# A change to a kernel

A Trainium2 kernel in raw Bass. Each change is traced through the code before it is run; then its result is given, and at the end why.

## The inputs

The reference program's inputs, by name, type and shape:

~~~text
x: float32 [8, 64, 1024]
ctx_2048: float32 [8, 1601, 1024]
mask_BxSx4224_bf0: bool [8, 64, 2112]
L0_xattn_wq: float32 [1024, 1024]
L0_xattn_wk: float32 [1024, 1024]
L0_xattn_wv: float32 [1024, 1024]
L0_xattn_wo: float32 [1024, 1024]
L0_attn_w_qkv: float32 [3072, 1024]
L0_attn_w_out: float32 [1024, 1024]
L0_ffn_Wg: float32 [8, 1024, 1024]
L0_ffn_Wu: float32 [8, 1024, 1024]
L0_ffn_Wd: float32 [8, 1024, 1024]
L0_ffn_Wr: float32 [1024, 8]
L0_ffn_temperature: float32 [1]
~~~

## The kernel

This version passes the check below. Parts that the changes do not touch are left out, as marked.

~~~python
import concourse.bass as bass
from concourse import mybir
from contextlib import ExitStack
F32 = mybir.dt.float32
F32R = mybir.dt.float32r
BF16 = mybir.dt.bfloat16
I32 = mybir.dt.int32
ALU = mybir.AluOpType
ACT = mybir.ActivationFunctionType
AX = mybir.AxisListType
P = 128
B, QL, D, KV = 8, 64, 1024, 1601
C = D // P
TOK = B * QL
TT = TOK // P
H, DH = 16, 64
NE, F = 8, 1024
HALF = 512
# ... lines 19 to 21 left out
KFULL = 3 * HALF
# ... lines 23 to 42 left out
CAP = 256
NT = CAP // P
ITEMS = 2 * NE
assert NT * P == CAP and 2 * CAP == TOK
ROPE = 3 * DH
LIST = 5
ROUTE = CAP + NE + NE * NE + 3 * TT
SCALE = 1.0 / 32.0
HEAD_SCALE = 0.125
CENTER = 0.36787944117144233
LOWER = 0.21231792754821915
UPPER = 0.5
def released():
    silent, table = 0, []
    def unit(sem, value):
        nonlocal silent
        if sem is None:
# ... lines 60 to 91 left out
class Steps:
    def __init__(self, engine, sem):
        self.engine, self.sem, self.n, self.k, self.i, self.per = engine, sem, 0, 0, 0, 0
    def done(self, ins):
        ins.then_inc(self.sem, 1)
        self.k += 1
    def wait(self):
        self.engine.wait_ge(self.sem, self.n + self.k + self.per * self.i)
# ... lines 100 to 104 left out
def perceiver_block(nc, x_d, ctx_d, keys_d, tail_d, w_d, wr_d, temp_d, ident_d, rope_d, route_d, count_d, out_d):
    with ExitStack() as ctx:
        def sb(name, shape, dt=F32):
            return ctx.enter_context(nc.sbuf_tensor(name, shape, dt))
        def sem(name):
            return ctx.enter_context(nc.semaphore(name))
# ... lines 111 to 114 left out
        ps = ctx.enter_context(nc.psum_tensor("ps", [P, 8, HALF], F32))
# ... lines 116 to 130 left out
        small = sb("small", [P, 15, TT * NE])
        item_w = sb("item_w", [P, TT, ITEMS])
        item_slot = sb("item_slot", [P, TT, ITEMS])
        meta = sb("meta", [P, 1 + NE], I32)
# ... lines 135 to 150 left out
        dve_step = sem("dve_step")
# ... lines 152 to 183 left out
        hp_ready = sem("hp_ready")
        hpt_ready = sem("hpt_ready")
        hpt_evac = sem("hpt_evac")
        ho_ready = sem("ho_ready")
        ho_hi = sem("ho_hi")
        ho_split = sem("ho_split")
        wr_hi_done = sem("wr_hi_done")
        wr_split = sem("wr_split")
        logits_ready = sem("logits_ready")
        z_ready = sem("z_ready")
        ez_ready = sem("ez_ready")
        dist_ready = sem("dist_ready")
        edist_ready = sem("edist_ready")
        silu_done = sem("silu_done")
        rope_loaded = sem("rope_loaded")
        route_loaded = sem("route_loaded")
# ... lines 200 to 206 stand in the diff
        list_summed = sem("list_summed")
        list_ready = sem("list_ready")
        target_ready = sem("target_ready")
        gathered = [sem(f"gathered{n}") for n in range(NT)]
        rows_turned = sem("rows_turned")
        xg_hi = sem("xg_hi")
        xg_done = sem("xg_done")
        gu_ready = sem("gu_ready")
        h_split = sem("h_split")
        y_ready = sem("y_ready")
        y_done = sem("y_done")
        scattered = sem("scattered")
        pool_passed = sem("pool_passed")
        meta_ready = sem("meta_ready")
        with ExitStack() as phase:
# ... lines 222 to 229 left out
            cols = pb("cols", [QL, 4, 2])
            mx, nb, sums, rinv = (cols[:, j, :] for j in range(4))
# ... lines 232 to 234 left out
            temp = small[:, 14, 31:32]
# ... lines 236 to 243 left out
            hmx, hsum, hinv = (heads[:, j, :] for j in range(3))
            rope_a, rope_b = sc[:, 0, :].rearrange("p (s n) -> p s n", s=2), sc[:, 1, :].rearrange("p (s n) -> p s n", s=2)
            xn2 = sc[:, :, :]
        with ExitStack() as phase:
            with ExitStack() as early:
                def eb(name, shape, dt=F32):
                    return early.enter_context(nc.sbuf_tensor(name, shape, dt))
                rows = eb("rows", [P, NT, D])
                y = eb("y", [P, NT, D])
                sel = eb("sel", [P, TT, CAP], BF16)
                token_w = eb("token_w", [P, TT, ITEMS, LIST], BF16)
                item_list = eb("item_list", [P, TT, LIST], BF16)
                listed = eb("listed", [P, NT, LIST])
                slot_token = eb("slot_token", [P, NT])
                slot_w = eb("slot_w", [P, NT])
# ... lines 259 to 269 stand in the diff
            earlier_expert = route_c[:, CAP + NE:CAP + NE + NE * NE]
            token_id, token_p, token_t = (route_c[:, CAP + NE + NE * NE + j * TT:CAP + NE + NE * NE + (j + 1) * TT]
                                          for j in range(3))
        silu = xq[:, TT * D:TT * D + 2 * CAP].rearrange("p (s n) -> p s n", s=2)
        xg = act_hi
        def xn_rows(n, t):
            if n == 2 and t >= 2:
                return qkt[:, :, :].rearrange("p (s c) n -> p s (c n)", s=2)[:, t - 2, :]
            return (xn1 if n == 0 else xn2)[:, t % 2, :]
        v = x
        free = released()
        release = {"gu_ready": gu_ready, "y_ready": y_ready, "out_ready": out_ready, "unit_used": unit_used,
                   "s_ready": s_ready, "o_ready": o_ready}
        assert len(free) == U_FFN + NE * PER_EXPERT
        block = ctx.enter_context(nc.Block())
        @block.sync
        def _(sp):
            def load(k, src, per=0, i=0, dst=None):
                if k >= RING:
                    sp.wait_ge(lo_done, k - RING + 1 + per * i)
                sp.dma_start(raw[:, k % RING, :] if dst is None else dst, src).then_inc(landed[k % RING], 16)
            def load_keys(k, b, per=0, i=0, first=False):
# ... lines 292 to 295 left out
                if first:
# ... lines 297 to 317 left out
            load_keys(U_KEYS0, 0, first=True)
# ... lines 319 to 330 left out
            sp.wait_ge(meta_ready, 1)
            more = sp.value_load(meta[0:1, 0:1], min_val=0, max_val=NE)
            with sp.If(more > 0):
                with sp.Fori(0, more) as j:
                    e = sp.value_load(meta[0:1, bass.ds(j + 1, 1)], min_val=0, max_val=NE - 1)
# ... lines 336 to 338 left out
        def _(pool):
# ... lines 340 to 360 left out
            pool.dma_start(count_c[:, :], count_d).then_inc(count_loaded, 16)
# ... lines 362 to 365 left out
            def gather(e):
                pool.wait_ge(list_ready, e + 1)
                pool.sem_inc(pool_passed, 1)
                pool.wait_ge(x_norm_stored, 16 * TT)
                for n in range(NT):
                    pool.indirect_dma_start(rows[:, n, :], None, x_norm_d,
                                            bass.IndirectOffsetOnAxis(ap=source[:, n:n + 1], axis=0))\
                        .then_inc(gathered[n], 16)
            def scatter(e):
                for g in range(2):
                    for n in range(NT):
# ... lines 377 to 379 left out
                        pool.indirect_dma_start(out_d.rearrange("t (g d) -> (t g) d", g=2),
                                                bass.IndirectOffsetOnAxis(ap=target[:, g, n:n + 1], axis=0),
                                                y[:, n, g * HALF:(g + 1) * HALF], None, compute_op=ALU.add)\
                            .then_inc(scattered, 16)
            gather(0)
            for e in range(NE):
                if e + 1 < NE:
                    gather(e + 1)
                scatter(e)
            pool.wait_ge(scattered, 64 * NE + 16)
            pool.wait_ge(meta_ready, 1)
            more = pool.value_load(meta[0:1, 0:1], min_val=0, max_val=NE)
            with pool.If(more > 0):
                with pool.Fori(0, more) as j:
                    gather(j + NE)
                    scatter(j + NE)
# ... lines 396 to 401 stand in the diff
        TQ_BANK, S_BANK, HO_BANK = 2, 6, 4
        P_BANK = (6, 6, 2, 6)
        KEY_LAST, VALUE_LAST = "keys", "values"
        def part(buf, k, kind):
            if kind == KEY_LAST:
                return buf[:, k % RING, 0:C * (KTAIL + QL)]
            if kind == VALUE_LAST:
                return buf[0:KREM, k % RING, :]
            return buf[:, k % RING, :]
        def kind_of(pos):
            return {6: KEY_LAST, 13: VALUE_LAST}.get(pos % PER_BATCH)
        @block.scalar
        def _(act):
            def split(k, per=0, i=0, kind=None, used=None):
                act.wait_ge(landed[k % RING], 16 * (per // RING) * i + 16 * (k // RING + 1))
# ... lines 417 to 472 left out
            def step(s, i=0, loop=False, nxt=True):
                per = 2 * PER_BATCH if loop else 0
                k0 = U_KEYS0 + 7 + PER_BATCH * s
                for pos in range(0 if nxt else 7, PER_BATCH):
# ... lines 477 to 487 left out
                    if pos == (4 if nxt else 7):
                        if not nxt:
                            ot_hi(s - 1, s - 1)
                        for h, (a, e) in enumerate(((0, 8), (8, NCH))):
# ... lines 492 to 553 left out
            act.activation(small[:, 14, 30:31], eps[:, :], ACT.Exp)
# ... lines 555 to 586 left out
            act.activation(small[:, 14, 29:30], eps[:, :], ACT.Exp).then_inc(y_done, 1)
            act.wait_ge(z_ready, 1)
            act.activation(small[:, 1, :], small[:, 0, :], ACT.Exp, scale=-1.0).then_inc(ez_ready, 1)
            act.wait_ge(dist_ready, 1)
            act.activation(small[:, 5, :], small[:, 4, :], ACT.Exp, scale=-1.0 / 0.1).then_inc(edist_ready, 1)
            act.activation(small[:, 6, :], small[:, 4, :], ACT.Exp, scale=-1.0 / 0.3).then_inc(edist_ready, 1)
            def turned_hi(e):
                for b in range(4):
                    act.wait_ge(rows_turned, 4 * e + (b + 1))
                    act.activation(xg[:, 2 * b:2 * b + 2, 0:CAP],
                                   ps[:, TURN_BANK + b, :].rearrange("p (c n) -> p c n", c=2),
                                   ACT.Copy).then_inc(xg_hi, 1)
            def item(e, u0, first, more):
                if first:
# ... lines 601 to 603 left out
                for k in range(PER_EXPERT):
                    if more or k + AHEAD < PER_EXPERT:
                        split(u0 + k + AHEAD, PER_EXPERT, e, used=(gu_ready, 8 * e + 1) if k == 0 else None)
                    if k < 8:
                        act.wait_ge(gu_ready, 8 * e + (k + 1))
                        act.activation(silu[:, k % 2, :], ps[:, k % 2, 0:CAP], ACT.Silu).then_inc(silu_done, 1)
                    if k == 7 and more:
                        turned_hi(e + 1)
                    if k in (9, 11):
                        g = (k - 9) // 2
                        act.wait_ge(target_ready, e + 1)
                        for n in range(NT):
# ... lines 616 to 622 left out
            act.wait_ge(meta_ready, 1)
            more = act.value_load(meta[0:1, 0:1], min_val=0, max_val=NE)
            with act.If(more > 0):
                with act.Fori(0, more) as j:
                    item(j + NE, U_FFN, True, False)
        @block.vector
        def _(dve):
            steps = Steps(dve, dve_step)
            def split(k, per=0, i=0, kind=None):
                dve.wait_ge(hi_done, k + 1 + per * i)
                dve.tensor_tensor(part(lo, k, kind), part(raw, k, kind), part(hi, k, kind),
                                  ALU.subtract).then_inc(lo_done, 1)
            def moments(t):
                for h in range(2):
                    steps.done(dve.bn_stats(stats[:, t, h, :], x[:, t, h * HALF:(h + 1) * HALF]))
                steps.wait()
                dve.bn_aggr(mv[:, t, :], stats[:, t, :, :].rearrange("p h n -> p (h n)")).then_inc(stats_ready, 1)
            def normalise(n, t):
                dve.wait_ge(std_ready, TT * n + t + 1)
                steps.done(dve.reciprocal(rstd[:, t:t + 1], std[:, t:t + 1]))
                steps.wait()
                if t >= 2 and n < 2:
                    dve.wait_ge(ln_turned, 2 * TT * n + 2 * (t - 2) + 2)
                dve.tensor_scalar(xn_rows(n, t), x[:, t, :], mv[:, t, 0:1], rstd[:, t:t + 1],
                                  ALU.subtract, ALU.mult).then_inc(xn_ready, 1)
            def transposed_lo(n, t):
                for h in range(2):
                    j = 2 * t + h
                    to = (slice(None), slice(4 * h, 4 * h + 4), slice(t * P, (t + 1) * P))
                    dve.wait_ge(ln_hi, 2 * TT * n + j + 1)
                    dve.tensor_tensor(act_lo[to], ps[:, LN_BANK + j % 4, :].rearrange("p (c n) -> p c n", c=4),
                                      act_hi[to], ALU.subtract).then_inc(ln_lo, 1)
# ... lines 655 to 667 left out
            dve.tensor_tensor(wr_lo[:, :, :], wr_raw[:, :, :], wr_hi[:, :, :], ALU.subtract).then_inc(wr_split, 1)
# ... lines 669 to 691 left out
            def q_lo(s, b, i=0):
                dve.wait_ge(q_hi_done, s + 1 + 2 * i)
                dve.tensor_tensor(qs[:, s % 2, :, QL:P], q[:, b, :, :], qs[:, s % 2, :, 0:QL],
                                  ALU.subtract).then_inc(q_split, 1)
            def score_add(s, j, i=0):
                n = 4 * s + j
                w = HALF if j < 3 else KTAIL + QL
                at = j * HALF if j < 3 else KFULL - 1
# ... lines 700 to 702 left out
                dve.tensor_tensor(S[0:QL, s % 2, at:at + w], ps[0:QL, j, 0:w], lorow[:, j % 2, 0:w],
                                  ALU.add).then_inc(s_evac, 1)
            def row_max(s, i=0):
                dve.wait_ge(s_evac, 4 * s + 4 + 8 * i)
                steps.done(dve.tensor_reduce(mx[:, s % 2:s % 2 + 1], S[0:QL, s % 2, :], AX.X, ALU.max))
                steps.wait()
                dve.tensor_scalar(nb[:, s % 2:s % 2 + 1], mx[:, s % 2:s % 2 + 1], -SCALE, None,
                                  ALU.mult).then_inc(negmax_ready, 1)
            def ot_lo(s, b, i=0):
                dve.wait_ge(ot_hi_done, s + 1 + 2 * i)
                dve.tensor_tensor(act_lo[:, :, bass.ds(b * QL, QL)], ps[:, 6, :].rearrange("p (c n) -> p c n", c=C),
                                  act_hi[:, :, bass.ds(b * QL, QL)], ALU.subtract).then_inc(ot_split, 1)
            def step(s, i=0, loop=False, nxt=True):
                per = 2 * PER_BATCH if loop else 0
                k0 = U_KEYS0 + 7 + PER_BATCH * s
                for pos in range(0 if nxt else 7, PER_BATCH):
# ... lines 719 to 729 left out
                    if pos == (4 if nxt else 7):
                        if not nxt:
                            ot_lo(s - 1, s - 1)
                        for h, (a, e) in enumerate(((0, 8), (8, NCH))):
                            dve.wait_ge(pt_hi_done, 2 * s + h + 1 + 4 * i)
                            dve.tensor_tensor(pt[:, a:e, QL:P],
                                              ps[:, 4 + h, 0:(e - a) * QL].rearrange("p (k n) -> p k n", n=QL),
                                              pt[:, a:e, 0:QL], ALU.subtract).then_inc(pt_split, 1)
# ... lines 738 to 741 left out
                    if pos == 13:
                        dve.wait_ge(olo_ready, s + 1 + 2 * i)
                        dve.tensor_tensor(O[:, :], ps[0:QL, 6:8, :].rearrange("p a n -> p (a n)"), olo[:, :],
                                          ALU.add).then_inc(o_evac, 1)
                        steps.done(dve.reciprocal(rinv[:, s % 2:s % 2 + 1], sums[:, s % 2:s % 2 + 1]))
                        dve.wait_ge(o_evac, s + 1 + 2 * i)
                        steps.wait()
                        dve.tensor_scalar(O[:, :], O[:, :], rinv[:, s % 2:s % 2 + 1], None,
                                          ALU.mult).then_inc(o_norm, 1)
# ... lines 751 to 762 left out
            with dve.Fori(0, 3) as i:
                steps.loop(i, 4)
                step(1, i, True)
                step(2, i, True)
                steps.end(3)
# ... lines 768 to 770 left out
            def add(base, out, bank, g, t):
                dve.wait_ge(out_ready, out + g * TT + t + 1)
                to = x[:, t, g * HALF:(g + 1) * HALF]
                dve.tensor_tensor(to, ps[:, bank, :], to, ALU.add).then_inc(evacuated, 1)
            def add_and_norm(n, base, out, bank):
                for t in range(TT):
                    add(base, out, bank(t), 1, t)
# ... lines 778 to 784 left out
            for t in range(TT):
                add(O_WO, O_WO, t, 0, t)
# ... lines 787 to 791 left out
            cos8 = cos_t.unsqueeze(1).to_broadcast([P, 8, DH])
            sin4 = sin_t.rearrange("p (n w) -> p n w", w=2)
            def rope(g, t, i):
                n = 4 * g + t
                bank = 4 * g + t
# ... lines 797 to 799 left out
                steps.done(dve.tensor_tensor(a.rearrange("p (h d) -> p h d", d=DH),
                                             ps[:, bank, :].rearrange("p (h d) -> p h d", d=DH), cos8, ALU.mult))
                pw = ps[:, bank, :].rearrange("p (h n w) -> p h n w", n=DH // 2, w=2)
                bw = b.rearrange("p (h n w) -> p h n w", n=DH // 2, w=2)
                for w in range(2):
                    steps.done(dve.tensor_tensor(bw[:, :, :, w], pw[:, :, :, 1 - w],
                                                 sin4[:, :, w].unsqueeze(1).to_broadcast([P, 8, DH // 2]), ALU.mult))
                steps.wait()
                dve.tensor_tensor(qk[:, t, bass.ds(i * D + g * HALF, HALF)], a, b, ALU.add).then_inc(evacuated, 1)
# ... lines 809 to 816 left out
            def heads_scores(t):
                dve.wait_ge(hs_ready, t + 1)
                s3 = sc[:, t % 2, :].rearrange("p (h n) -> p h n", n=DH)
                dve.scalar_tensor_tensor(out=s3, in0=ps[:, S_BANK:S_BANK + 2, :].rearrange("p a (c n) -> p (a c) n", n=DH),
                                         scalar=HEAD_SCALE, in1=mask_t.unsqueeze(1).to_broadcast([P, H, DH]),
                                         op0=ALU.mult, op1=ALU.add).then_inc(hs_used, 1)
                dve.wait_ge(hs_used, t + 1)
                steps.done(dve.tensor_reduce(hmx, s3, AX.X, ALU.max))
                steps.wait()
                dve.tensor_tensor(s3, s3, hmx.unsqueeze(2).to_broadcast([P, H, DH]),
                                  ALU.subtract).then_inc(hs_shifted, 1)
            def heads_norm(t):
                s3 = sc[:, t % 2, :].rearrange("p (h n) -> p h n", n=DH)
                dve.wait_ge(hs_exp, t + 1)
                steps.done(dve.tensor_reduce(hsum, s3, AX.X, ALU.add))
                steps.wait()
                steps.done(dve.reciprocal(hinv, hsum))
                steps.wait()
                dve.tensor_tensor(s3, s3, hinv.unsqueeze(2).to_broadcast([P, H, DH]),
                                  ALU.mult).then_inc(hp_ready, 1)
            def heads_out(t):
                dve.wait_ge(ho_hi, t + 1)
                to = [a[:, :, t * P:(t + 1) * P].rearrange("p c (b n) -> p b c n", b=2) for a in (act_lo, act_hi)]
                dve.tensor_tensor(to[0], ps[:, HO_BANK:HO_BANK + 2, :].rearrange("p b (c n) -> p b c n", c=C), to[1],
                                  ALU.subtract).then_inc(ho_split, 1)
            def add_out(g, t):
                if g == 0:
                    dve.wait_ge(x_mid_loaded[t], 16)
                add(E_WOUT, O_WOUT, t % 2, g, t)
# ... lines 846 to 860 left out
            split(U_WOUT + 3)
            add_out(0, 1)
            heads_out(3)
            add_out(0, 2)
            add_out(0, 3)
            split(U_FFN)
            split(U_FFN + 1)
            add_and_norm(2, E_WOUT, O_WOUT, lambda t: t % 2)
            split(U_FFN + 2)
            def sm(j):
                return small[:, j, :]
            def sm3(j):
                return small[:, j, :].rearrange("p (t e) -> p t e", e=NE)
            def dep(ins):
                steps.done(ins)
# ... lines 876 to 997 stand in the diff
                    dve.tensor_tensor(xg[:, 2 * b:2 * b + 2, CAP:2 * CAP],
                                      ps[:, TURN_BANK + b, :].rearrange("p (c n) -> p c n", c=2),
                                      xg[:, 2 * b:2 * b + 2, 0:CAP], ALU.subtract).then_inc(xg_done, 1)
            def item(e, u0, first, more):
                if first:
                    for k in range(AHEAD):
                        split(u0 + k, PER_EXPERT, e)
                    build_list(e, bass.ds(e, 1))
                    take_list(e)
                    turned_lo(e)
                take_target(e)
                for k in range(PER_EXPERT):
                    if more or k + AHEAD < PER_EXPERT:
                        split(u0 + k + AHEAD, PER_EXPERT, e)
                    if k < 8:
                        dve.wait_ge(silu_done, 8 * e + (k + 1))
                        steps.done(dve.tensor_tensor(silu[:, k % 2, :], ps[:, k % 2, CAP:2 * CAP],
                                                     silu[:, k % 2, :], ALU.mult))
                        steps.wait()
                        steps.done(dve.tensor_copy(h_hi[:, k, :], silu[:, k % 2, :]))
                        steps.wait()
                        dve.tensor_tensor(h_lo[:, k, :], silu[:, k % 2, :], h_hi[:, k, :],
                                          ALU.subtract).then_inc(h_split, 1)
                    if k == 1 and more:
                        build_list(e + 1, bass.ds(e + 1, 1))
                    if k == 3 and more:
# ... lines 1024 to 1029 stand in the diff
                item(e, U_FFN, False, True)
                steps.end(NE - 1)
            item(NE - 1, U_FFN, False, False)
            more = dve.value_load(meta[0:1, 0:1], min_val=0, max_val=NE)
            with dve.If(more > 0):
                with dve.Fori(0, more) as j:
                    steps.loop(j, 22)
                    item(j + NE, U_FFN, True, False)
                    steps.end(0)
        @block.tensor
        def _(pe):
            def unit_ready(k, per=0, i=0):
                pe.wait_ge(lo_done, k + 1 + per * i)
            def three(out, a_hi, a_lo, b_hi, b_lo, first, last):
                pe.matmul(out, a_hi, b_hi, start=first, stop=False)
                pe.matmul(out, a_hi, b_lo, start=False, stop=False)
# ... lines 1046 to 1058 left out
            def stationary_unit(k, out, wait, per=0, i=0):
                unit_ready(k, per, i)
                for j in range(2):
                    wait(j)
                    for c in range(C):
                        at = slice(j * D + c * P, j * D + (c + 1) * P)
                        ins = three(ps[:, out(j), :], hi[:, k % RING, at], lo[:, k % RING, at],
                                    act_hi[:, c, :], act_lo[:, c, :], c == 0, c == C - 1)
                    yield ins
            def projection(u0, base, first_bank=4, per=0, i=0, out_per=0, before=lambda half, t: None):
                for g in range(2):
                    bank = (first_bank + 4 * g) % 8
                    for half in range(2):
# ... lines 1072 to 1074 left out
                        for t in range(TT):
# ... lines 1076 to 1079 left out
                            for c in range(4):
                                cc = 4 * half + c
                                rows = slice(t * P, (t + 1) * P)
                                cols = slice(c * HALF, (c + 1) * HALF)
                                ins = three(ps[:, bank + t, :], act_hi[:, cc, rows], act_lo[:, cc, rows],
                                            hi[:, k % RING, cols], lo[:, k % RING, cols], cc == 0, cc == C - 1)
# ... lines 1086 to 1089 left out
            def chunk(u0, out, g, t, bank):
                for half in range(2):
                    k = u0 + 2 * g + half
                    unit_ready(k)
                    for c in range(4):
                        cc = 4 * half + c
                        rows = slice(t * P, (t + 1) * P)
                        cols = slice(c * HALF, (c + 1) * HALF)
                        ins = three(ps[:, bank, :], act_hi[:, cc, rows], act_lo[:, cc, rows],
                                    hi[:, k % RING, cols], lo[:, k % RING, cols], cc == 0, cc == C - 1)
# ... lines 1100 to 1103 left out
            for k in range(2 * RING):
# ... lines 1105 to 1107 left out
                for j, ins in enumerate(stationary_unit(k, lambda j: (2 * k + j) % 4, bank_free)):
                    ins.then_inc(out_ready, 1)
            projection(U_V, O_V)
            def score_block(s, u, i=0, per=0):
# ... lines 1112 to 1123 left out
                for c in range(n):
                    cc = 4 * (u % 2) + c
                    for b, buf in enumerate((hi, lo)):
# ... lines 1127 to 1141 left out
            def step(s, i=0, loop=False, nxt=True):
# ... lines 1143 to 1163 left out
                for u in range(7):
# ... lines 1165 to 1173 left out
                    for j in range(2):
                        kc = 2 * u + j
                        n = P if kc < 12 else (KREM if kc == 12 else QL)
                        for h in range(2):
                            at = slice(j * D + h * HALF, j * D + (h + 1) * HALF)
                            for b, buf in enumerate((hi, lo)):
                                ins = pe.matmul(ps[:, 6 + h, :], pt[0:n, kc, :], buf[0:n, k % RING, at],
# ... lines 1181 to 1278 left out
            def logits(t):
                pe.wait_ge(ln_lo, 4 * TT + 2 * t + 2)
                rows = slice(t * P, (t + 1) * P)
# ... lines 1282 to 1309 left out
            heads_p(3)
            w_chunk(1)
            heads_o(3)
            w_chunk(2)
            w_chunk(3)
            pe.wait_ge(wr_split, 1)
            w_chunk(4)
            w_chunk(5)
            norm(2, 0)
            w_chunk(6)
            norm(2, 1)
            logits(0)
            w_chunk(7)
            norm(2, 2)
            logits(1)
# ... lines 1325 to 1342 stand in the diff
                    for t in range(TT):
                        ins = pe.matmul(ps[:, LIST_BANK, 8 * n:8 * n + LIST], sel[:, t, n * P:(n + 1) * P],
                                        item_list[:, t, :], start=(t == 0), stop=(t == TT - 1))
                ins.then_inc(list_summed, 1)
            def turn_rows(e):
                pe.wait_ge(list_ready, e + 1)
                for n in range(NT):
                    pe.wait_ge(gathered[n], 16 * e + 16)
                for b in range(4):
                    for c in range(2):
                        for n in range(NT):
                            ins = pe.transpose(ps[:, TURN_BANK + b, c * CAP + n * P:c * CAP + (n + 1) * P],
                                               rows[:, n, (2 * b + c) * P:(2 * b + c + 1) * P], ident)
                    ins.then_inc(rows_turned, 1)
            def item(e, u0, first, more):
                if first:
                    pe.wait_ge(y_done, 4 * e + 1)
                    list_item(e)
                    turn_rows(e)
                pe.wait_ge(xg_done, 4 * e + 4)
                for f in range(8):
# ... lines 1364 to 1367 left out
                    elif f == 0:
                        pe.wait_ge(routed, 1)
                    for j in range(2):
                        for c in range(C):
                            at = slice(j * D + c * P, j * D + (c + 1) * P)
                            ins = three(ps[:, f % 2, j * CAP:(j + 1) * CAP], hi[:, k % RING, at], lo[:, k % RING, at],
                                        xg[:, c, 0:CAP], xg[:, c, CAP:2 * CAP], c == 0, c == C - 1)
                    ins.then_inc(gu_ready, 1)
                    if f == 2 and more:
                        list_item(e + 1)
                if more:
                    pe.wait_ge(y_done, 4 * e + 1)
                    turn_rows(e + 1)
                for g in range(2):
                    for half in range(2):
                        k = u0 + 8 + 2 * g + half
                        if g == 0:
                            pe.wait_ge(h_split, 8 * e + 4 * (half + 1))
                        elif half == 0 and more:
                            pe.wait_ge(xg_done, 4 * e + 8)
                        if half == 0:
                            pe.wait_ge(y_done, 4 * e + 1)
                        unit_ready(k, PER_EXPERT, e)
                        for n in range(NT):
                            for c in range(4):
                                cc = 4 * half + c
                                rows_of = slice(n * P, (n + 1) * P)
                                cols = slice(c * HALF, (c + 1) * HALF)
                                ins = three(ps[:, Y_BANK[g] + n, :], h_hi[:, cc, rows_of], h_lo[:, cc, rows_of],
                                            hi[:, k % RING, cols], lo[:, k % RING, cols], cc == 0, cc == C - 1)
                            if half == 1:
# ... lines 1399 to 1405 stand in the diff
            item(NE - 1, U_FFN, False, False)
            pe.wait_ge(meta_ready, 1)
            more = pe.value_load(meta[0:1, 0:1], min_val=0, max_val=NE)
            with pe.If(more > 0):
                with pe.Fori(0, more) as j:
                    item(j + NE, U_FFN, True, False)
def kernel(**inputs):
    import numpy as np
    import concourse.bacc as _bacc
    from concourse.bass_utils import run_bass_kernel_spmd as _run
    g = {k: np.asarray(v) for k, v in inputs.items()}
    def stationary(w):
        return w.reshape(C, P, -1, P).transpose(2, 1, 0, 3).reshape(-1, P, D)
    def pairs(a, b):
        return np.stack([a, b], axis=2).reshape(-1, P, UNIT)
    def moving(w):
# ... lines 1422 to 1424 left out
    units = [pairs(wq[0::2], wq[1::2]), pairs(wk[0::2], wk[1::2]), moving(g["L0_xattn_wv"].T),
             moving(g["L0_xattn_wo"].T)]
    units += [moving(qkv[:, n].reshape(D, D).T) for n in (0, 2, 1)]
    units.append(moving(g["L0_attn_w_out"].T))
    for e in range(NE):
        units.append(pairs(stationary(g["L0_ffn_Wg"][e]), stationary(g["L0_ffn_Wu"][e])))
        units.append(moving(g["L0_ffn_Wd"][e]))
# ... lines 1432 to 1444 left out
    route[:, 0:CAP] = np.arange(CAP)
    route[:, CAP:CAP + NE] = np.arange(NE)
    at = CAP + NE + NE * NE
    route[:, CAP + NE:at] = (np.arange(NE)[None, :] < np.arange(NE)[:, None]).reshape(-1)
    route[:, at + TT:at + 2 * TT] = np.arange(P)[:, None]
    route[:, at + 2 * TT:at + 3 * TT] = P * np.arange(TT)[None, :]
    route[:, at:at + TT] = route[:, at + TT:at + 2 * TT] + route[:, at + 2 * TT:at + 3 * TT]
    count = np.ones((P, 2 * P), np.float32)
    count[:, 0:P] = np.arange(P)[:, None] < np.arange(P)[None, :]
    arrays = {
# ... lines 1455 to 1464 left out
        "count": count,
    }
    arrays = {k: np.ascontiguousarray(v) for k, v in arrays.items()}
    nc = _bacc.Bacc("TRN2", target_bir_lowering=False, num_devices=1)
    args = [nc.dram_tensor(k, v.shape, F32, kind="ExternalInput").ap() for k, v in arrays.items()]
# ... lines 1470 to 1473 left out
~~~

## The check

Each version is built for the chip and then run in the instruction-level simulator with its race detector on. The run must end, and the outputs must be finite and agree with the reference within bounds. A version can fail by a data race, a semaphore race, a deadlock, NaN or inf, wrong values, a read of memory that it has not written, or a refusal by the build. The simulator fills memory that was never written with NaN and refuses most reads of bytes that still belong to an earlier tile.

## Change 1, to the kernel above

~~~diff
--- before.py
+++ after.py
@@ -200,7 +200,8 @@
         count_loaded = sem("count_loaded")
         member_ready = sem("member_ready")
         rank_ready = sem("rank_ready")
-        counts_ready = sem("counts_ready")
+        matrices_ready = sem("matrices_ready")
+        index_summed = sem("index_summed")
         routed = sem("routed")
         x_norm_stored = sem("x_norm_stored")
         sel_built = sem("sel_built")
@@ -259,11 +260,14 @@
                 source = eb("source", [P, NT], I32)
                 target = eb("target", [P, 2, NT], I32)
                 target_w = eb("target_w", [P, NT])
+                count_b = eb("count_b", [P, 3, P], BF16)
+                member_b = eb("member_b", [P, TT * NE], BF16)
             pb("qk_space", [P, TT, 2 * D])
             h_hi = pb("h_hi", [P, C, CAP], F32R)
             h_lo = pb("h_lo", [P, C, CAP], F32R)
             count_c = pb("count_c", [P, 2 * P])
             earlier, ones = count_c[:, 0:P], count_c[:, P:2 * P]
+            earlier_b, later_b, ones_b = (count_b[:, j, :] for j in range(3))
             route_c = pb("route_c", [P, ROUTE])
             places = route_c[:, 0:CAP]
             expert_ids = route_c[:, CAP:CAP + NE]
@@ -396,6 +400,7 @@
                     pool.wait_ge(scattered, 64 * j + (64 * (NE + 1) + 16))
         TURN_BANK = 2
         LIST_BANK = 5
+        FIRST_BANK = 7
         Y_BANK = (6, 2)
         LN_BANK = 4
         LOGITS_BANK = 3
@@ -876,122 +881,127 @@
                 steps.wait()
             dve.wait_ge(route_loaded, 16)
             dve.wait_ge(temp_loaded, 16)
+            dve.wait_ge(count_loaded, 16)
+            dve.tensor_copy(earlier_b, earlier)
+            dve.tensor_tensor(later_b, ones, earlier, ALU.subtract)
+            dve.tensor_copy(ones_b, ones).then_inc(matrices_ready, 1)
+            for j, column in enumerate((token_p, token_t)):
+                steps.done(dve.tensor_copy(token_w[:, :, :, j], column.unsqueeze(2).to_broadcast([P, TT, ITEMS])))
             dep(dve.reciprocal(temp, temp))
             dve.wait_ge(logits_ready, 1)
             dve.tensor_scalar(sm(0), ps[:, LOGITS_BANK, 0:TT * NE], temp, None, ALU.mult).then_inc(z_ready, 1)
             dve.wait_ge(ez_ready, 1)
             dep(dve.tensor_scalar(sm(2), sm(1), 1.0, None, ALU.add))
             dep(dve.reciprocal(sm(3), sm(2)))
+            steps.done(dve.tensor_scalar(sm(8), sm(3), -1.0, CENTER, ALU.mult, ALU.add))
             dep(dve.tensor_scalar(sm(7), sm(3), LOWER, None, ALU.is_ge))
-            dep(dve.scalar_tensor_tensor(out=sm(7), in0=sm(3), scalar=UPPER, in1=sm(7),
-                                         op0=ALU.is_le, op1=ALU.mult))
-            dep(dve.tensor_scalar(sm(8), sm(3), -1.0, CENTER, ALU.mult, ALU.add))
-            dep(dve.tensor_scalar(sm(9), sm(3), CENTER, None, ALU.subtract))
-            dve.tensor_tensor(sm(4), sm(8), sm(9), ALU.max).then_inc(dist_ready, 1)
-            dve.wait_ge(edist_ready, 2)
-            dep(dve.tensor_tensor(sm(5), sm(5), sm(7), ALU.mult))
-            dep(dve.tensor_reduce(small[:, 10, 0:TT], sm3(5), AX.X, ALU.add))
-            dep(dve.tensor_scalar(small[:, 10, TT:2 * TT], small[:, 10, 0:TT], 1e-8, None, ALU.is_lt))
+            dve.scalar_tensor_tensor(out=sm(4), in0=sm(3), scalar=CENTER, in1=sm(8),
+                                     op0=ALU.subtract, op1=ALU.max).then_inc(dist_ready, 1)
+            dve.wait_ge(dist_ready, 1)
             larger, equal = (silu[:, j, :].rearrange("p (t e j) -> p t e j", e=NE, j=NE) for j in range(2))
-            other = sm3(6).unsqueeze(2).to_broadcast([P, TT, NE, NE])
-            own = sm3(6).unsqueeze(3).to_broadcast([P, TT, NE, NE])
-            steps.done(dve.tensor_tensor(larger, other, own, ALU.is_gt))
-            dep(dve.tensor_tensor(equal, other, own, ALU.is_ge))
+            other = sm3(4).unsqueeze(2).to_broadcast([P, TT, NE, NE])
+            own = sm3(4).unsqueeze(3).to_broadcast([P, TT, NE, NE])
+            steps.done(dve.tensor_tensor(equal, other, own, ALU.is_le))
+            steps.done(dve.tensor_tensor(larger, other, own, ALU.is_lt))
+            steps.wait()
+            steps.done(dve.scalar_tensor_tensor(out=sm(7), in0=sm(3), scalar=UPPER, in1=sm(7),
+                                                op0=ALU.is_le, op1=ALU.mult))
             dep(dve.tensor_tensor(equal, equal, earlier_expert.rearrange("p (e j) -> p e j", j=NE).unsqueeze(1)
                                   .to_broadcast([P, TT, NE, NE]), ALU.mult))
+            steps.done(dve.tensor_reduce(small[:, 10, 0:TT], sm3(7), AX.X, ALU.max))
             dep(dve.tensor_tensor(larger, larger, equal, ALU.max))
+            steps.done(dve.tensor_scalar(small[:, 10, TT:2 * TT], small[:, 10, 0:TT], 0.5, None, ALU.is_lt))
             dep(dve.tensor_reduce(sm3(11), larger, AX.X, ALU.add))
-            dep(dve.scalar_tensor_tensor(out=sm(13), in0=sm(11), scalar=2.0, in1=sm(6),
-                                         op0=ALU.is_lt, op1=ALU.mult))
-            def normalised(j, at):
-                dep(dve.tensor_reduce(small[:, 14, at:at + TT], sm3(j), AX.X, ALU.add))
-                dep(dve.tensor_scalar(small[:, 14, at:at + TT], small[:, 14, at:at + TT], 1e-8, None, ALU.max))
-                dep(dve.reciprocal(small[:, 14, at + TT:at + 2 * TT], small[:, 14, at:at + TT]))
-                dep(dve.tensor_tensor(sm3(j), sm3(j),
-                                      small[:, 14, at + TT:at + 2 * TT].unsqueeze(2).to_broadcast([P, TT, NE]),
-                                      ALU.mult))
-            normalised(13, 0)
-            flag = small[:, 10, TT:2 * TT].unsqueeze(2).to_broadcast([P, TT, NE])
-            dep(dve.tensor_tensor(sm3(13), sm3(13), flag, ALU.mult))
-            dep(dve.tensor_scalar(small[:, 10, 2 * TT:3 * TT], small[:, 10, TT:2 * TT], -1.0, 1.0, ALU.mult, ALU.add))
-            dep(dve.tensor_tensor(sm3(5), sm3(5), small[:, 10, 2 * TT:3 * TT].unsqueeze(2).to_broadcast([P, TT, NE]),
+            none = small[:, 10, TT:2 * TT].unsqueeze(2).to_broadcast([P, TT, NE])
+            dep(dve.scalar_tensor_tensor(out=sm3(13), in0=sm3(11), scalar=2.0, in1=none, op0=ALU.is_lt, op1=ALU.mult))
+            dep(dve.tensor_tensor(sm(0), sm(7), sm(13), ALU.max))
+            dve.tensor_copy(member_b[:, :], sm(0)).then_inc(member_ready, 1)
+            dve.wait_ge(rank_ready, 1)
+            rank3, later3 = (ps[:, j, 0:TT * NE].rearrange("p (t e) -> p t e", e=NE) for j in range(2))
+            dep(dve.tensor_tensor(sm3(1), later3, token_id.unsqueeze(2).to_broadcast([P, TT, NE]), ALU.add))
+            dep(dve.tensor_tensor(sm3(2), rank3, sm3(1), ALU.subtract))
+            dep(dve.tensor_tensor(sm3(2), sm3(2), sm3(0), ALU.mult))
+            dep(dve.tensor_tensor(item_slot[:, :, 0:NE], sm3(1), sm3(2), ALU.add))
+            for t in range(TT):
+                dve.tensor_scalar(sel[:, t, :], places, item_slot[:, t, 0:1], None, ALU.is_equal).then_inc(sel_built, 1)
+            count, number, has = (small[:, 12, j * NE:(j + 1) * NE] for j in range(3))
+            dve.tensor_copy(count, ps[:, 1, TT * NE:TT * NE + NE]).then_inc(routed, 1)
+            dve.wait_ge(index_summed, 1)
+            dep(dve.tensor_copy(listed[:, :, 0:2], ps[:, LIST_BANK, 0:NT * 8].rearrange("p (n k) -> p n k", k=8)
+                                [:, :, 0:2]))
+            dve.tensor_tensor(source[:, :], listed[:, :, 0], listed[:, :, 1], ALU.add).then_inc(list_ready, 1)
+            dve.wait_ge(edist_ready, 2)
+            steps.done(dve.tensor_tensor(sm(5), sm(5), sm(7), ALU.mult))
+            dep(dve.tensor_tensor(sm(6), sm(6), sm(13), ALU.mult))
+            dep(dve.tensor_tensor(sm(5), sm(5), sm(6), ALU.add))
+            dep(dve.tensor_reduce(small[:, 14, 0:TT], sm3(5), AX.X, ALU.add))
+            dep(dve.tensor_scalar(small[:, 14, 0:TT], small[:, 14, 0:TT], 1e-8, None, ALU.max))
+            dep(dve.reciprocal(small[:, 14, TT:2 * TT], small[:, 14, 0:TT]))
+            dep(dve.tensor_tensor(sm3(5), sm3(5), small[:, 14, TT:2 * TT].unsqueeze(2).to_broadcast([P, TT, NE]),
                                   ALU.mult))
-            dep(dve.tensor_tensor(sm(5), sm(5), sm(13), ALU.add))
-            normalised(5, 2 * TT)
-            dve.wait_ge(edist_ready, 2)
-            dve.tensor_scalar(sm(0), sm(5), 0.0, None, ALU.is_gt).then_inc(member_ready, 1)
             def three_parts(items):
-                w, rest = item_w[:, :, items], item_slot[:, :, items]
+                w, rest = item_w[:, :, items], sm3(1)
                 dep(dve.tensor_copy(token_w[:, :, items, 2], w))
                 dep(dve.tensor_tensor(rest, w, token_w[:, :, items, 2], ALU.subtract))
                 dep(dve.tensor_copy(token_w[:, :, items, 3], rest))
                 dep(dve.tensor_tensor(token_w[:, :, items, 4], rest, token_w[:, :, items, 3], ALU.subtract))
-            for j, column in enumerate((token_p, token_t)):
-                steps.done(dve.tensor_copy(token_w[:, :, :, j], column.unsqueeze(2).to_broadcast([P, TT, ITEMS])))
             dep(dve.tensor_copy(item_w[:, :, 0:NE], sm3(5)))
             three_parts(slice(0, NE))
-            dve.wait_ge(member_ready, 1)
-            dve.wait_ge(rank_ready, 1)
-            dve.wait_ge(counts_ready, 1)
-            rank3 = ps[:, 0, 0:TT * NE].rearrange("p (t e) -> p t e", e=NE)
-            dep(dve.tensor_tensor(sm3(1), ps[:, 1, 0:NE].unsqueeze(1).to_broadcast([P, TT, NE]),
-                                  token_id.unsqueeze(2).to_broadcast([P, TT, NE]), ALU.add))
-            dep(dve.tensor_tensor(sm3(1), sm3(1), rank3, ALU.subtract))
-            dep(dve.tensor_tensor(sm3(2), rank3, sm3(1), ALU.subtract))
-            dep(dve.tensor_tensor(sm3(2), sm3(2), sm3(0), ALU.mult))
-            dep(dve.tensor_tensor(item_slot[:, :, 0:NE], sm3(1), sm3(2), ALU.add))
-            def build_list(e, of, later=True):
-                if later:
-                    dve.wait_ge(list_summed, e)
+            dve.tensor_copy(item_list[:, :, :], token_w[:, :, 0:1, :].rearrange("p t a k -> p t (a k)"))\
+               .then_inc(sel_built, 1)
+            dve.wait_ge(list_summed, 1)
+            dep(dve.tensor_copy(listed[:, :, 2:LIST], ps[:, FIRST_BANK, 0:NT * 8].rearrange("p (n k) -> p n k", k=8)
+                                [:, :, 2:LIST]))
+            def slot_values():
+                steps.done(dve.tensor_tensor(slot_token[:, :], listed[:, :, 0], listed[:, :, 1], ALU.add))
+                dep(dve.tensor_tensor(slot_w[:, :], listed[:, :, 3], listed[:, :, 4], ALU.add))
+                dep(dve.tensor_tensor(slot_w[:, :], slot_w[:, :], listed[:, :, 2], ALU.add))
+            slot_values()
+            def overflow():
+                dve.wait_ge(routed, 1)
+                dep(dve.tensor_scalar(has, count, float(CAP), None, ALU.is_gt))
+                dep(dve.memset(number[:, 0:1], 0.0))
+                for e in range(NE - 1):
+                    dep(dve.tensor_tensor(number[:, e + 1:e + 2], number[:, e:e + 1], has[:, e:e + 1], ALU.add))
+                one = small[:, 6:8, :].rearrange("p a (x e) -> p (a x) e", e=NE)
+                for j in range(NE):
+                    steps.done(dve.scalar_tensor_tensor(out=one[:, j, :], in0=number, scalar=float(j), in1=has,
+                                                        op0=ALU.is_equal, op1=ALU.mult))
+                steps.wait()
+                over = small[:, 3, :].rearrange("p (t e) -> p t e", e=NE)
+                dep(dve.tensor_scalar(over, item_slot[:, :, 0:NE], float(CAP), None, ALU.subtract))
+                both = small[:, 8:10, :].rearrange("p a (x e) -> p (a x) e", e=NE)
+                for src, to in ((sm3(5), item_w), (over, item_slot)):
+                    for t in range(TT):
+                        dep(dve.tensor_tensor(both, one, src[:, t:t + 1, :].to_broadcast([P, NE, NE]), ALU.mult))
+                        dep(dve.tensor_reduce(to[:, t, NE:ITEMS], both, AX.X, ALU.add))
+                    if to is item_w:
+                        three_parts(slice(NE, ITEMS))
+                dep(dve.tensor_tensor(both, one, expert_ids.unsqueeze(1).to_broadcast([P, NE, NE]), ALU.mult))
+                dep(dve.tensor_reduce(small[:, 10, 1:NE + 1], both, AX.X, ALU.add))
+                dep(dve.tensor_reduce(small[:, 10, 0:1], has, AX.X, ALU.add))
+                dve.tensor_copy(meta[:, :], small[:, 10, 0:NE + 1]).then_inc(meta_ready, 1)
+                dve.wait_ge(meta_ready, 1)
+            def build_list(e, of):
+                dve.wait_ge(list_summed, e)
                 for t in range(TT):
                     dve.tensor_scalar(sel[:, t, :], places, item_slot[:, t, of], None,
                                       ALU.is_equal).then_inc(sel_built, 1)
                 dve.tensor_copy(item_list[:, :, :], token_w[:, :, of, :].rearrange("p t a k -> p t (a k)"))\
                    .then_inc(sel_built, 1)
-            def take_list(e, later=True):
+            def take_list(e):
                 dve.wait_ge(list_summed, e + 1)
                 dep(dve.tensor_copy(listed[:, :, :], ps[:, LIST_BANK, 0:NT * 8].rearrange("p (n k) -> p n k", k=8)
                                     [:, :, 0:LIST]))
-                if later:
-                    dve.wait_ge(rows_turned, 4 * e)
+                dve.wait_ge(rows_turned, 4 * e)
                 dve.tensor_tensor(source[:, :], listed[:, :, 0], listed[:, :, 1], ALU.add).then_inc(list_ready, 1)
-                steps.done(dve.tensor_tensor(slot_token[:, :], listed[:, :, 0], listed[:, :, 1], ALU.add))
-                dep(dve.tensor_tensor(slot_w[:, :], listed[:, :, 3], listed[:, :, 4], ALU.add))
-                dep(dve.tensor_tensor(slot_w[:, :], slot_w[:, :], listed[:, :, 2], ALU.add))
+                slot_values()
             def take_target(e):
                 dve.wait_ge(scattered, 64 * e + 16)
                 for g in range(2):
                     steps.done(dve.tensor_scalar(target[:, g, :], slot_token[:, :], 2.0, float(g), ALU.mult, ALU.add))
                 steps.wait()
                 dve.tensor_copy(target_w[:, :], slot_w[:, :]).then_inc(target_ready, 1)
-            build_list(0, slice(0, 1), False)
-            count, number, has = (small[:, 2, j * NE:(j + 1) * NE] for j in range(3))
-            dve.tensor_copy(count, ps[:, 1, 0:NE]).then_inc(routed, 1)
-            take_list(0, False)
-            dve.wait_ge(routed, 1)
-            dep(dve.tensor_scalar(has, count, float(CAP), None, ALU.is_gt))
-            dep(dve.memset(number[:, 0:1], 0.0))
-            for e in range(NE - 1):
-                dep(dve.tensor_tensor(number[:, e + 1:e + 2], number[:, e:e + 1], has[:, e:e + 1], ALU.add))
-            one = small[:, 6:8, :].rearrange("p a (x e) -> p (a x) e", e=NE)
-            for j in range(NE):
-                steps.done(dve.scalar_tensor_tensor(out=one[:, j, :], in0=number, scalar=float(j), in1=has,
-                                                    op0=ALU.is_equal, op1=ALU.mult))
-            steps.wait()
-            over = small[:, 3, :].rearrange("p (t e) -> p t e", e=NE)
-            dep(dve.tensor_scalar(over, item_slot[:, :, 0:NE], float(CAP), None, ALU.subtract))
-            both = small[:, 8:10, :].rearrange("p a (x e) -> p (a x) e", e=NE)
-            for src, to in ((sm3(5), item_w), (over, item_slot)):
-                for t in range(TT):
-                    dep(dve.tensor_tensor(both, one, src[:, t:t + 1, :].to_broadcast([P, NE, NE]), ALU.mult))
-                    dep(dve.tensor_reduce(to[:, t, NE:ITEMS], both, AX.X, ALU.add))
-                if to is item_w:
-                    three_parts(slice(NE, ITEMS))
-            dep(dve.tensor_tensor(both, one, expert_ids.unsqueeze(1).to_broadcast([P, NE, NE]), ALU.mult))
-            dep(dve.tensor_reduce(small[:, 10, 1:NE + 1], both, AX.X, ALU.add))
-            dep(dve.tensor_reduce(small[:, 10, 0:1], has, AX.X, ALU.add))
-            dve.tensor_copy(meta[:, :], small[:, 10, 0:NE + 1]).then_inc(meta_ready, 1)
-            dve.wait_ge(meta_ready, 1)
             def turned_lo(e):
                 for b in range(4):
                     dve.wait_ge(xg_hi, 4 * e + (b + 1))
@@ -1024,6 +1034,8 @@
                         take_list(e + 1)
                     if k == 7 and more:
                         turned_lo(e + 1)
+                    if k == 8 and not more and not first:
+                        overflow()
             turned_lo(0)
             with dve.Fori(0, NE - 1) as e:
                 steps.loop(e, 22)
@@ -1325,18 +1337,25 @@
             norm(2, 3)
             logits(2)
             logits(3)
+            pe.wait_ge(matrices_ready, 1)
             pe.wait_ge(member_ready, 1)
-            pe.wait_ge(count_loaded, 16)
-            member = small[:, 0, :].rearrange("p (t e) -> p t e", e=NE)
+            member = member_b[:, :].rearrange("p (t e) -> p t e", e=NE)
+            for out, diagonal, pairs in ((0, earlier_b, [(t, u) for t in range(TT) for u in range(t)]),
+                                         (1, later_b, [(t, u) for t in range(TT) for u in range(t + 1, TT)])):
+                pe.matmul(ps[:, out, 0:TT * NE], diagonal, member_b[:, :], start=True, stop=False)
+                for t, u in pairs:
+                    pe.matmul(ps[:, out, t * NE:(t + 1) * NE], ones_b, member[:, u, :],
+                              start=False, stop=(t, u) == pairs[-1])
             for t in range(TT):
-                ins = pe.matmul(ps[:, 1, 0:NE], ones, member[:, t, :], start=(t == 0), stop=(t == TT - 1))
-            ins.then_inc(counts_ready, 1)
-            ins = pe.matmul(ps[:, 0, 0:TT * NE], earlier, small[:, 0, :], start=True, stop=False)
-            for t in range(1, TT):
-                for u in range(t):
-                    ins = pe.matmul(ps[:, 0, t * NE:(t + 1) * NE], ones, member[:, u, :],
-                                    start=False, stop=(t == TT - 1 and u == t - 1))
+                ins = pe.matmul(ps[:, 1, TT * NE:TT * NE + NE], ones_b, member[:, t, :],
+                                start=(t == 0), stop=(t == TT - 1))
             ins.then_inc(rank_ready, 1)
+            def first_list(bank, cols, moving):
+                for n in range(NT):
+                    for t in range(TT):
+                        ins = pe.matmul(ps[:, bank, 8 * n + cols.start:8 * n + cols.stop],
+                                        sel[:, t, n * P:(n + 1) * P], moving[:, t, cols], start=(t == 0), stop=(t == TT - 1))
+                return ins
             def list_item(e):
                 pe.wait_ge(sel_built, (TT + 1) * e + (TT + 1))
                 for n in range(NT):
@@ -1399,7 +1418,10 @@
                                 ins.then_inc(y_ready, 1)
                         if half == 0:
                             ins.then_inc(unit_used, 1)
-            list_item(0)
+            pe.wait_ge(sel_built, TT)
+            first_list(LIST_BANK, slice(0, 2), token_w[:, :, 0, :]).then_inc(index_summed, 1)
+            pe.wait_ge(sel_built, TT + 1)
+            first_list(FIRST_BANK, slice(2, LIST), item_list).then_inc(list_summed, 1)
             turn_rows(0)
             with pe.Fori(0, NE - 1) as e:
                 item(e, U_FFN, False, True)
~~~

### Trace

1. The hunks in order.
- Semaphores: `counts_ready` goes; `matrices_ready` and `index_summed` come.
- Early buffers: `count_b` [P,3,P] BF16 and `member_b` [P,32] BF16, with views `earlier_b, later_b, ones_b`.
- `FIRST_BANK = 7`.
- Vector routing is rewritten: `small` rows 0 to 14, `silu` halves, PSUM banks 0, 1, 5, 7, `sel`, `token_w`, `item_list`, `listed`, `source`. Overflow work becomes `overflow()`. `build_list` and `take_list` lose `later`.
- Vector `item` calls `overflow()` at k == 8 of the last static item.
- Tensor: BF16 rank, later and count matmuls, with `first_list` added.
- Tensor: `list_item(0)` becomes two list passes, to banks 5 and 7.

2. Space. Growth is 3*128*2 = 768 B plus 32*2 = 64 B per partition, inside `early`. That stack closes before `pb("qk_space", [P, TT, 2 * D])`, so later buffers do not move. The early buffers hold 8192 + 8192 + 2048 + 640 and about 130 B, plus the 832 new bytes, so about 20.0 KB. `qk_space` is 32 KB if it is four-byte (its dtype default is F32). The new bytes stay inside that reservation.

3. Is `count_b` written over live attention data? The write follows `add_and_norm(2, ...)`, whose `add` waits on `out_ready` for every w_out chunk. The printed tensor code issues `heads_o(3)` before the final w_out chunks, and the Trainium skill's TensorE page states that matmuls complete in program order. Readers of `qk` are therefore done. The placement lines of the first phase are left out; nothing printed puts other live data there.

4. Matrix producers. `dve.wait_ge(count_loaded, 16)` now precedes the reads of `earlier` and `ones`, and the tensor engine no longer reads `count_c`. Three writes follow; only `ones_b` carries `.then_inc(matrices_ready, 1)`. Can `earlier_b` or `later_b` be late? None reads another's output, so no same-engine read-after-write is involved. The Trainium skill's PSUM page calls the VectorE queue strict FIFO, and the VectorE page says the next op waits for the pipe to empty, but warns that this is not a data-visibility fence. That leaves a small question about the bare writes. Later increments help: `member_ready` comes after many vector instructions and `dep` waits, and the tensor engine waits for it before its first read as well. The reads are far behind the writes in practice.

5. Could `count_loaded` hang? The load is `pool.dma_start(count_c[:, :], count_d).then_inc(count_loaded, 16)`, before `gather(0)`, whose wait is `list_ready`. Pool lines before it are left out. All earlier vector products (xn, ln_lo) have been issued by this point, so no printed wait makes a cycle.

6. Distances. `sm(8)` uses `steps.done`, then `dep` on `sm(7)` waits for both. `sm(4) = max(sm3 - CENTER, sm8)` equals the old value. `dve.wait_ge(dist_ready, 1)` orders the comparisons that read it. ACT reads `sm(4)` simultaneously but writes only `sm(5)` and `sm(6)`, which vector does not touch until `edist_ready` 2. Smaller distance means larger exponential, so `is_lt` and `is_le` replace `is_gt` and `is_ge` correctly.

7. Mask chain. `steps.wait()` closes `equal` and `larger`. The `sm(7)` upper-bound update is followed by `dep(equal * earlier_expert)`, whose wait covers it. The row maximum of `sm7` is covered by `dep(larger ...)`; the `is_lt 0.5` flag by `dep(reduce sm3(11))`. `sm(13) = (rank < 2) * none`, and `sm(0)` is the maximum of the masks. The ACT read of `sm(0)` ended at `ez_ready`. Exponentials with distance below about 0.64 exceed 1e-8, so the flag matches the old threshold.

8. Rank algebra. `earlier[k,m] = k < m`; `later_b = 1 - earlier` is k >= m. Bank 0 with pairs u < t gives members before the token. Bank 1 with u > t gives members at or after it, which equals count minus rank. Thus `later3 + token_id` equals the old `count + token_id - rank`. Zeros, ones and counts up to 512 are exact with BF16 inputs and fp32 accumulation.

9. Written bits. In bank 1 the whole-width start covers columns 0:32, then six pair matmuls accumulate, the last being (2,3) with stop. The count then starts at columns 32:40 and clears the bank's bits, not its data; no matmul adds to 0:32 afterwards. The count accumulates t = 0..3 and `rank_ready` rides the last. Column groups t = 0, 1 and 3 have no stop of their own; the Trainium skill says `last_mm` has no observable effect on hardware, which does not speak for the simulator.

10. First list. Four `sel` writes each increment `sel_built`; tensor waits for TT = 4, then bank 5 columns 8n+0..1 read `token_w[:, :, 0, 0:2]`. Columns 0 and 1 were written early, and later `dep` waits cover them before `sel`. No unwritten column 2..4 is read. Vector waits `index_summed`, copies exactly `[:, :, 0:2]`, writes `source` and increments `list_ready`.

11. Second list. Weights, `three_parts` and `item_list` follow; the fifth `sel_built` increment meets tensor's TT+1 wait. Bank 7 columns 8n+2..4 are written, then `list_summed` becomes 1. Vector copies `2:LIST`. Together the two copies fill all five columns. Later, `build_list(1)` waits `list_summed` 1, and `list_item(1)` waits 10 = 5 + 5, which agrees.

12. Bank hazards. Bank 7 served `LN_BANK + j % 4`; `logits(3)` waits `ln_lo` at 16 + 6 + 2 = 24, all of them, so it is free. Its next writer is Y_BANK g = 0, which waits `h_split` 4, produced after vector reads bank 7. Bank 5 is rewritten by `turn_rows(0)` only after `list_ready` 1, which follows vector's bank 5 copy. Banks 0 and 1 are guarded by `routed`, whose `count` copy follows the rank reads.

13. Is there a wait cycle? Tensor waits for `item_list`; vector reaches it after `index_summed`, already issued, and `edist_ready`, which ACT gives from `dist_ready`. Then vector waits `list_summed`, which tensor gives. No cycle.

14. Scratch reuse. `rest` is now `sm3(1)`, dead after `item_slot`. `count, number, has` occupy row 12, columns 0:24 of 32, which no other printed line uses. Overflow uses rows 3, 6 to 10, while `sm3(5)` still holds normalised weights. The single normalisation replaces two that differ only by rounding.

15. Loop counts. `take_list` has 1 + 3 steps, `take_target` 2, and eight k trips 2 each: 4 + 2 + 16 = 22, as in `steps.loop(e, 22)`. `overflow()` runs only for `not more and not first`, the static last item, so the loops keep 22. The body of `loop` is left out.

16. Late `meta_ready`. At k = 8 of item 7 vector has issued that item's `h_split`. ACT and tensor wait for meta after their last item; pool after `scattered` 64*8+16 = 528. None feeds `overflow()`. It writes item columns 8:16, untouched by tensor, which now reads only `item_list`.

17. Weighing. No certain fault was found. The riskiest new access is tensor's read of `earlier_b` and `later_b`, whose writes carry no own increment; FIFO issue on vector and the later `member_ready` wait close it in practice. The bank 7 reuse closes at `h_split`. The forecast is a pass.

Verdict before the run: it passes the check (chance of passing: 80 in 100).

### Result

The version passed the check. It also gave the right result on a Trainium2 chip.

## Why change 1 passed

A near version failed with a data race:

~~~text
PsumBankConflict: PSUM bank conflict (core 0): PE WRITE(ps) and the earlier DVE READ(ps) both use PSUM bank 5, partitions 0-31, and nothing orders them: the earlier instruction is DVE instruction #519 and engine PE is only synchronized with DVE instructions through #518.
Prior Instruction I-2988 : DVE TensorCopy wait:S[list_summed]>=1 out=[dt.float32@listed_set+2:[[10, 128], [5, 2], [1, 3]]] in=[dt.float32@ps_set+2562:[[4096, 128], [8, 2], [1, 3]]]  update:S[dve_step]++1
[cut]
~~~

From that version to this one:

~~~diff
--- before.py
+++ after.py
@@ -401,4 +401,5 @@
         TURN_BANK = 2
         LIST_BANK = 5
+        FIRST_BANK = 7
         Y_BANK = (6, 2)
         LN_BANK = 4
@@ -950,5 +951,5 @@
                .then_inc(sel_built, 1)
             dve.wait_ge(list_summed, 1)
-            dep(dve.tensor_copy(listed[:, :, 2:LIST], ps[:, LIST_BANK, 0:NT * 8].rearrange("p (n k) -> p n k", k=8)
+            dep(dve.tensor_copy(listed[:, :, 2:LIST], ps[:, FIRST_BANK, 0:NT * 8].rearrange("p (n k) -> p n k", k=8)
                                 [:, :, 2:LIST]))
             def slot_values():
@@ -1350,8 +1351,8 @@
                                 start=(t == 0), stop=(t == TT - 1))
             ins.then_inc(rank_ready, 1)
-            def first_list(cols, moving):
+            def first_list(bank, cols, moving):
                 for n in range(NT):
                     for t in range(TT):
-                        ins = pe.matmul(ps[:, LIST_BANK, 8 * n + cols.start:8 * n + cols.stop],
+                        ins = pe.matmul(ps[:, bank, 8 * n + cols.start:8 * n + cols.stop],
                                         sel[:, t, n * P:(n + 1) * P], moving[:, t, cols], start=(t == 0), stop=(t == TT - 1))
                 return ins
@@ -1419,7 +1420,7 @@
                             ins.then_inc(unit_used, 1)
             pe.wait_ge(sel_built, TT)
-            first_list(slice(0, 2), token_w[:, :, 0, :]).then_inc(index_summed, 1)
+            first_list(LIST_BANK, slice(0, 2), token_w[:, :, 0, :]).then_inc(index_summed, 1)
             pe.wait_ge(sel_built, TT + 1)
-            first_list(slice(2, LIST), item_list).then_inc(list_summed, 1)
+            first_list(FIRST_BANK, slice(2, LIST), item_list).then_inc(list_summed, 1)
             turn_rows(0)
             with pe.Fori(0, NE - 1) as e:
~~~

The riskiest point is the split list. `list_ready` now fires after only the first copy from PSUM, `listed[:, :, 0:2]`, so it no longer covers the second copy, `listed[:, :, 2:LIST]`. `turn_rows(0)` waits on `list_ready` and `gathered`, then writes banks `TURN_BANK + b`, 2 to 5.

In the near version the weight list also went to `LIST_BANK`, 5. The message names the second copy: a DVE TensorCopy waiting `list_summed` >= 1, three columns from offset 2, still reading bank 5. PE is ordered only through DVE #518, likely the `item_list` copy whose `sel_built` increment meets `pe.wait_ge(sel_built, TT + 1)`; the read is #519. The conflicting PE write is likely the b = 3 transposes of `turn_rows(0)`.

`FIRST_BANK = 7` moves that list out of the way. Bank 5's last vector read now precedes `list_ready`. Bank 7 is next written by `Y_BANK[0] + n` at n = 1, after `pe.wait_ge(xg_done, 4 * e + 4)` and the `h_split` wait, both raised by vector after the copy. Before the change, one `take_list` read all columns ahead of `list_ready`, which protected bank 5.

The rule, from the message and the PSUM page: two engines' accesses to one bank and quadrant need an ordering.

The trace in hindsight. The forecast was right. Step 12 decided it: bank 5 is rewritten only after `list_ready` 1, and bank 7 only after `h_split` 4; `xg_done` 4 already orders bank 7 earlier.

Step 16 is false in "which now reads only `item_list`": the first pass of `first_list` also reads `token_w[:, :, 0, :]`, columns 0:2. That is item 0, outside 8:16, so its finding stands.

Step 17 names `earlier_b` and `later_b` as the riskiest access; the near run places the narrow spot at bank 5.

Steps 3, 5 and 15 rested partly on left-out lines. The passes settle the doubt of step 4 for these runs, in the simulator and on the chip.

To carry over. When a change fires a semaphore after only part of a PSUM read, check every wait on it that guards a later write to the same bank; a remaining read needs its own ordering or another bank whose next writer waits for it.
